# A change to a kernel

A Trainium2 kernel in raw Bass. Each change is traced through the code before it is run; then its result is given, and at the end why.

## The inputs

From the reference program:

~~~python
kernel_name = 'mk_lm_tower_d1_tok_ids256_r4_b7be50'
~~~

The reference program's inputs, by name, type and shape:

~~~text
x: int32 [2, 2048]
L0_tok_ple_table: float32 [32000, 512]
L0_attn_ln_g: float32 [64]
L0_attn_ln_b: float32 [64]
L0_attn_in_w: float32 [256, 64]
L0_attn_conv_w: float32 [128, 4]
L0_attn_conv_b: float32 [128]
L0_attn_out_w: float32 [64, 256]
L0_attn_f_in_w: float32 [256, 128]
L0_attn_f_conv_w: float32 [128, 4]
L0_attn_f_conv_b: float32 [128]
L0_attn_f_xproj_w: float32 [40, 128]
L0_attn_f_dt_w: float32 [128, 8]
L0_attn_f_dt_b: float32 [128]
L0_attn_f_Alog: float32 [128, 16]
L0_attn_f_D: float32 [128]
L0_attn_f_out_w: float32 [128, 128]
L0_attn_b_in_w: float32 [256, 128]
L0_attn_b_conv_w: float32 [128, 4]
L0_attn_b_conv_b: float32 [128]
L0_attn_b_xproj_w: float32 [40, 128]
L0_attn_b_dt_w: float32 [128, 8]
L0_attn_b_dt_b: float32 [128]
L0_attn_b_Alog: float32 [128, 16]
L0_attn_b_D: float32 [128]
L0_attn_b_out_w: float32 [128, 128]
L0_ffn_router_w: float32 [32, 64]
L0_ffn_router_b: float32 [32]
L0_ffn_W1: float32 [32, 64, 16]
L0_ffn_b1: float32 [32, 16]
L0_ffn_W2: float32 [32, 16, 64]
L0_ffn_b2: float32 [32, 64]
~~~

## The kernel

This version passes the check below. Parts that the changes do not touch are left out, as marked.

~~~python
from contextlib import ExitStack
import numpy as np
import concourse.bass as bass
from concourse import mybir
from concourse.alu_op_type import AluOpType as ALU
ACT = mybir.ActivationFunctionType
F32 = mybir.dt.float32
BF16 = mybir.dt.bfloat16
I32 = mybir.dt.int32
AX = mybir.AxisListType.X
P = 128
T = 512
NQ = 4
NR = 4
BIG = float(2.0 ** 120)
EPS = 1e-5
class Chain:
    def __init__(self, eng, sem):
        self.eng, self.sem, self.k = eng, sem, 0
    def mark(self, ins):
        ins.then_inc(self.sem, 1)
        self.k += 1
    def wait(self):
        self.eng.wait_ge(self.sem, self.k)
    def step(self, ins):
        self.mark(ins)
        self.wait()
def build(nc, ins, out):
# ... lines 29 to 31 left out
    DM = ins["L0_attn_ln_g"].shape[0]
# ... lines 33 to 35 left out
    E, _, H = ins["L0_ffn_W1"].shape
# ... lines 37 to 43 left out
    NBLK = E * H // P
# ... lines 45 to 75 left out
    dve_nth, pool_nth = {}, {}
# ... lines 77 to 92 left out
    with ExitStack() as ctx:
# ... lines 94 to 96 left out
        def sem(name):
            if name not in sems:
                sems[name] = ctx.enter_context(nc.semaphore(name))
            return sems[name]
        def wait(eng, name, value):
            if value > 0:
                eng.wait_ge(sem(name), value)
        ps = ctx.enter_context(nc.psum_tensor("ps", [P, 8, T], F32))
# ... lines 105 to 107 left out
        ident = sb("ident", [P, P])
# ... lines 109 to 115 left out
        XR = DM + E + 1
# ... lines 117 to 119 left out
        negA = sb("negA", [P, 2, NQ, NR])
        dt_b = sb("dt_b", [P, 2])
# ... lines 122 to 124 left out
        w1 = sb("w1", [XR, NBLK, P])
# ... lines 126 to 128 left out
        rank = sb("rank", [P, E])
# ... lines 130 to 133 left out
        ranki = sb("ranki", [P, E], I32)
# ... lines 135 to 139 left out
        st = sb("st", [P, NR, NQ, T])
        dtS = sb("dtS", [P, 2, NQ, T])
        duS = sb("duS", [P, 2, NQ, T])
        repB = sb("repB", [P, 2, 2, T])
        repC = sb("repC", [P, 2, NR, T])
        v_ = sb("v_", [P, T])
        e_ = sb("e_", [P, T])
        l_ = sb("l_", [P, T])
        dt = sb("dt", [P, T])
        du = sb("du", [P, T])
        bc_sb = sb("bc_sb", [2 * NS, T])
        ga = sb("ga", [P, T])
# ... lines 152 to 158 left out
        xfT = sb("xfT", [XR, 2, T])
# ... lines 160 to 165 left out
        def carve(at, *shape, rows=P):
            n = int(np.prod(shape))
            v = staging[0:rows, at:at + n]
            if len(shape) > 1:
                names = "abcd"[:len(shape)]
                v = v.rearrange(f"p ({' '.join(names)}) -> p {' '.join(names)}",
                                **{k: s for k, s in zip(names, shape)})
            return v, at + n
        in_w, a = carve(0, 2, DM)
        conv_w, a = carve(a, 3, 4)
        dir_w, a = carve(a, 2, 2, P)
        taps, a = carve(a, 2, 2, DM)
        dir_taps, a = carve(a, 2, 4, P)
        xbc, a = carve(a, 2, P, rows=2 * NS)
        xdt, a = carve(a, 2, P, rows=R)
        dt_w, a = carve(a, 2, R)
        dskip, a = carve(a, 2)
        dir_ow, a = carve(a, 2, P)
        out_w, a = carve(a, 4 * DM, rows=DM)
        router_w, a = carve(a, DM, rows=E)
        alog, a = carve(a, 2, NQ, NS)
        idx_f, a = carve(a, P, rows=TILES)
        idx_g, a = carve(a, P, rows=TILES)
# ... lines 189 to 194 stand in the diff
        def conv_wT(d, k):
            return wT[:, 2 + 4 * d + k, :]
        Y, SHORT, PRE, ZED, LONG = 3, 4, 5, 6, 7
        BANKS = {12: (PRE, LONG, PRE, LONG), 13: (PRE, LONG, PRE, LONG), 14: (PRE, 0, 1, 2), 15: (0, 1, 2, Y)}
        def out_bank(u):
            return SHORT if u == UNITS - 1 else PRE if u in BANKS else LONG
        lg_ps = ps[:, ZED, 256:256 + TC * E].rearrange("p (t e) -> p t e", e=E)
        eq_ps = ps[:, ZED, 384:384 + TC * E].rearrange("p (t e) -> p t e", e=E)
# ... lines 203 to 215 left out
        def decay_bank(u, r, q):
            return ps[:, (NQ * NR * u + NQ * r + q) % 3, :]
# ... lines 218 to 260 left out
        def _(sp):
# ... lines 262 to 271 left out
            def store_dt(u):
                sp.wait_ge(sem("dt_ready"), u + 1)
                sp.dma_start(dt_dram[u], dt[:]).then_inc(sem("dt_in_dram"), 16)
            def store_du(u):
                sp.wait_ge(sem("du_ready"), u + 1)
                sp.dma_start(du_dram[u], du[:]).then_inc(sem("du_in_dram"), 16)
            def first_half(h):
                two = slice(2 * h, 2 * h + 2)
                sp.wait_ge(sem("dt_in_dram"), 16)
                for m in range(4):
                    sp.dma_start(dtS[32 * m:32 * m + 32, 0, two],
                                 dt_dram[0].rearrange("(q d) t -> d q t", d=32)[:, two]).then_inc(sem(f"dt_first_{h}"), 16)
                sp.wait_ge(sem("du_in_dram"), 16)
                for m in range(4):
                    sp.dma_start(duS[32 * m:32 * m + 32, 0, two],
                                 du_dram[0].rearrange("(q d) t -> d q t", d=32)[:, two]).then_inc(sem(f"du_first_{h}"), 16)
            def load_dt(u):
                wait(sp, "decay_ready", NQ * NR * (u - 1))
# ... lines 290 to 293 left out
            def load_du(u):
                if u >= 2:
                    sp.wait_ge(sem("dbu_dve"), dve_nth[u - 2, NR - 1])
                if u >= 3:
                    sp.wait_ge(sem("dbu_pool"), pool_nth[u - 2, on_pool(u - 2)[-1]])
                sp.wait_ge(sem("du_in_dram"), 16 * (u + 1))
# ... lines 300 to 314 left out
            def load_C(u):
                wait(sp, "hc_ready", NR * (u - 1))
# ... lines 317 to 360 left out
        def _(pool):
# ... lines 362 to 366 left out
            pool.affine_select(out=ident[:], in_=ident[:], compare_op=ALU.not_equal, fill=1.0, base=0,
                               pattern=[[-1, P]], channel_multiplier=1).then_inc(sem("ident_ready"), 1)
# ... lines 369 to 377 left out
            def dt_times_x(u):
                pool.wait_ge(sem("dt_ready"), u + 1)
                wait(pool, "du_in_dram", 16 * u)
                pool.wait_ge(sem("x_ready"), u + 1)
                pool.tensor_tensor(du[:], dt[:], x_of(u), ALU.mult).then_inc(sem("du_ready"), 1)
            def input_product(u, r):
                pool.wait_ge(sem(f"duS_in_{u % 2}"), spread(u))
                pool.wait_ge(sem(f"repB_in_{u % 2}"), spread(u))
                wait(pool, "folded", NR * (u - 1) + r + 1)
                row = repB[:, u % 2, on_pool(u).index(r), :].unsqueeze(1).broadcast_to([P, NQ, T])
                pool.tensor_tensor(st[:, r], duS[:, u % 2], row, ALU.mult).then_inc(sem("dbu_pool"), 1)
            def by_c(u, r):
                if r == 0:
                    pool.wait_ge(sem(f"repC_in_{u % 2}"), 64 * (u // 2 + 1))
                pool.wait_ge(sem("scanned"), scan_nth(u, r, NQ - 1))
# ... lines 393 to 395 left out
                pool.tensor_tensor(st[:, r], st[:, r], row, ALU.mult).then_inc(sem("hc_ready"), 1)
# ... lines 397 to 399 left out
            ch.step(pool.memset(maskf, 0.0))
            fill_where(maskf.rearrange("p n (e h) -> p n e h", h=H),
                       [[-(P // H), NBLK], [-1, P // H], [0, H]], 0, -BIG)
            pool.iota(ranki[:], pattern=[[-1, E]], base=E, channel_multiplier=0).then_inc(sem("consts"), 1)
# ... lines 404 to 411 left out
            pool.wait_ge(sem("x_ready"), 1)
            for t in range(TB, TB + 4):
                gather(t)
            for u in range(UNITS):
                if u:
                    by_c(u - 1, NR - 1)
# ... lines 418 to 426 stand in the diff
                by_c(u, 0)
                by_c(u, 1)
                if u + 1 < UNITS:
                    input_product(u + 1, 0)
# ... lines 431 to 437 left out
            for q in range(NQ - 1):
                pool.wait_ge(sem("scanned"), scan_nth(u, NR - 1, q))
                pool.tensor_tensor(st[:, NR - 1, q], st[:, NR - 1, q], repC[:, u % 2, NR - 1, :], ALU.mult) \
                    .then_inc(sem("hc_ready"), 1)
        @block.tensor
        def _(pe):
            pe.wait_ge(sem("ident_ready"), 1)
            pe.wait_ge(sem("ids_clamped"), 1)
            pe.transpose(ps[:, 7, 0:TILES], idx_f, ident[0:TILES, 0:TILES]).then_inc(sem("idx_ps"), 1)
# ... lines 447 to 461 left out
            def way_b_weights():
# ... lines 463 to 470 left out
                pe.wait_ge(sem("wT_copied"), 7)
                turn(2, 0, xbc[:, 1])
                turn(2, P, dt_w[:, 1]).then_inc(sem("wT_ps"), 1)
            def dt_weights(d, copies):
                pe.wait_ge(sem("wT_copied"), copies)
                pe.matmul(ps[:, 2 if d else PRE, 2 * P:3 * P], xdt[:, d], dt_wT[:, d], start=True, stop=True) \
                  .then_inc(sem("dtproj_ps"), 1)
            def turn_chunk(n):
                pe.wait_ge(sem("u2_ready"), n + 1)
                wait(pe, "uT_ready", 2 * n)
                if n >= CB:
                    pe.wait_ge(sem("gate_ready"), n if n > CB else CB - 1)
                if n == 3:
                    pe.wait_ge(sem("bc_in_sbuf"), 2)
                for t in range(TC):
                    mm = pe.transpose(ps[:, LONG, t * P:t * P + P], flat(u2d[:, t]), ident[:])
                mm.then_inc(sem("turned"), 1)
            def x_chunk(n, bank):
                pe.wait_ge(sem("uT_ready"), 2 * n + 2)
                wait(pe, "act_ready", n if n >= CB else min(n, 2))
# ... lines 491 to 497 stand in the diff
                    pe.wait_ge(sem("u_added"), CB)
                c = n % CB
                for s in range(2):
                    mm = pe.matmul(ps[:, bank, :], wT[:, s, :], uT[:, c * T + 3 - 2 * s:c * T + 3 - 2 * s + T],
                                   start=(s == 0), stop=(s == 1))
# ... lines 503 to 509 stand in the diff
                    pe.wait_ge(sem("act_ready"), CB + 1 if n == CB - 1 else n + 1)
                    pe.wait_ge(sem("gate_ready"), n)
                c = n % CB
                pe.matmul(ps[:, bank, :], gate_wT[:], uT[0:DM, c * T + 3:c * T + 3 + T],
                          start=True, stop=True).then_inc(sem("gate_ps"), 1)
            def conv(u, bank):
# ... lines 516 to 523 stand in the diff
                    mm = pe.matmul(ps[:, bank, :], conv_wT(way(u), k), act_at(u, 6 - k if way(u) else k),
                                   start=(k == 0), stop=(k == 3))
                mm.then_inc(sem("conv_ps"), 1)
            def zed(u, bank, at):
                wait(pe, "z_ready", u)
                if u == 0:
                    pe.wait_ge(sem("act_ready"), 4)
                    pe.wait_ge(sem("wT_late"), 1)
# ... lines 532 to 538 left out
            def pre(u):
                pe.wait_ge(sem("x_ready"), u + 1)
                wait(pe, "dt_ready", u)
                pe.wait_ge(sem("dtproj_ready"), min(u, 1) + 1)
                pe.matmul(ps[:, PRE, :], dtproj[:, way(u), :], x_of(u), start=True, stop=True) \
                  .then_inc(sem("pre_ps"), 1)
            def sum_dt(u):
                pe.wait_ge(sem("sp_c"), u + 1)
                pe.matmul(ps[:, PRE, :], ident[:], l_[:], start=True, stop=False)
                pe.matmul(ps[:, PRE, :], minus[:], e_[:], start=False, stop=False)
                pe.matmul(ps[:, PRE, :], ident[:], v_[:], start=False, stop=True).then_inc(sem("dt_ps"), 1)
            def bc(u):
                pe.wait_ge(sem("x_ready"), u + 1)
                if u >= 2:
                    pe.wait_ge(sem("dbu_dve"), dve_nth[u - 2, 1 if u > 2 else NR - 1])
                elif u:
                    pe.wait_ge(sem("uT_ready"), 6)
                else:
                    pe.wait_ge(sem("wT_late"), 1)
                pe.matmul(ps[0:2 * NS, LONG if u == 1 else SHORT, :], wT[:, 15, 2 * NS * way(u):2 * NS * way(u) + 2 * NS], x_of(u),
                          start=True, stop=True).then_inc(sem("bc_ps"), 1)
            def b_rows(u, r):
                if r == 0:
# ... lines 562 to 568 stand in the diff
                        pe.wait_ge(sem("bc_in_sbuf"), 3)
                elif r == 2:
                    if u:
                        pe.wait_ge(sem("gated"), u)
                    else:
                        pe.wait_ge(sem("dbu_dve"), dve_nth[u, 1])
                elif u:
                    pe.wait_ge(sem("x0_added"), u)
                else:
                    pe.wait_ge(sem("dbu_dve"), dve_nth[u, 2])
                pe.matmul(ps[:, SHORT, :], Bw[:, way(u), r, :], x_of(u), start=True, stop=True) \
                  .then_inc(sem("b_ps"), 1)
            def skip_product(u):
# ... lines 582 to 588 stand in the diff
                    pe.matmul(ps[:, Y, :], nought[:], flat(Bw[:, 0]),
                              start=start, stop=False, skip_group_check=True)
            def write_nought(n, bank):
                for _ in range(n):
                    pe.matmul(ps[:, bank, :], nought[:], nought[:].unsqueeze(1).broadcast_to([P, TC, P]),
                              start=True, stop=True)
            def sum_states(u, r):
                pe.wait_ge(sem("hc_ready"), NR * u + r + 1)
                for q in range(NQ):
                    mm = pe.matmul(ps[32 * q:32 * q + 32, Y, :], fold[:], st[:, r, q],
                                   start=False, stop=(r == NR - 1), skip_group_check=True)
                mm.then_inc(sem("folded"), 1)
            def way_out(u):
# ... lines 602 to 604 left out
                elif u + 1 < UNITS:
                    pe.wait_ge(sem("dbu_dve"), dve_nth[u + 1, 1])
                else:
                    pe.wait_ge(sem("dbu_dve"), dve_nth[u, NR - 1])
                pe.matmul(ps[:, SHORT, :], wT[:, 12 + way(u), :], z_of(u), start=True, stop=True) \
                  .then_inc(sem("way_out"), 1)
            def partial(u):
                pe.wait_ge(sem("gated"), u + 1)
                if is_unit(u + 1) and 2 in on_dve(u + 1):
                    pe.wait_ge(sem("dbu_dve"), dve_nth[u + 1, 2])
# ... lines 615 to 637 left out
            def turn_choice(u):
# ... lines 639 to 643 left out
                else:
                    pe.wait_ge(sem("gate_ready"), NCH)
# ... lines 646 to 648 left out
            def free_bank(u, k):
                m = nth(u)
                if u < UNITS - 2:
                    if k == 0 and u == QUICK[0]:
                        pe.wait_ge(sem("dt_ready"), UNITS)
# ... lines 654 to 662 left out
                elif u < UNITS - 1:
                    if k == 0:
                        pe.wait_ge(sem("fin_ready"), m)
                    else:
                        pe.wait_ge(sem("scanned"), scan_nth(UNITS - 1, NR - 1, NQ - 1))
# ... lines 668 to 671 left out
            def hidden(u, k):
# ... lines 673 to 681 left out
                pe.matmul(ps[:, bank, :], w1[:, k, :], xfT_of(u), start=True, stop=True) \
                  .then_inc(sem("hidden_ps"), 1)
            def experts_out(u):
# ... lines 685 to 688 left out
                for k in range(NBLK + 1):
# ... lines 690 to 693 left out
                    for h in range(2):
                        half = slice(h * T // 2, (h + 1) * T // 2)
                        w, src = (w2[:, k, :], hid[:, k, half]) if k < NBLK else (b2[:], ohT[:, half])
                        mm = pe.matmul(ps[DM * h:DM * h + DM, bank, 0:T // 2], w, src, start=(k == 0),
                                       stop=(k == NBLK), skip_group_check=True)
                mm.then_inc(sem("moe_ps"), 1)
            def turn_back(u):
                pe.wait_ge(sem("moe_relu"), nth(u) + 1)
                for g in range(TC // 2):
# ... lines 703 to 708 stand in the diff
            turn_chunk(0)
            dt_weights(1, 9)
            write_nought(1, 0)
            x_chunk(0, 1)
            write_nought(1, 0)
            conv(0, 1)
# ... lines 715 to 738 stand in the diff
            pre(2)
            sum_states(0, 1)
            bc(2)
            b_rows(1, 1)
            sum_dt(2)
            for u in range(1, UNITS):
# ... lines 745 to 749 left out
                if 1 < u < UNITS:
                    b_rows(u, 1)
                if is_unit(u - 1):
                    add_nought(1)
# ... lines 754 to 826 left out
            for q in range(NQ):
                if q == 2:
                    logits(before)
                if q < NQ - 1:
                    pe.wait_ge(sem("hc_ready"), NR * UNITS + q)
# ... lines 832 to 854 left out
        def _(sc):
# ... lines 856 to 865 left out
            def decay_rates(d):
                sc.wait_ge(sem(f"way_in_{d}"), WAY[d])
                for m in range(4):
                    rows = slice(32 * m, 32 * m + 32)
                    sc.activation(negA[rows, d], alog[rows, d].rearrange("p q (r m) -> p q r m", m=4)[:, :, :, m],
                                  ACT.Exp).then_inc(sem("expA"), 1)
            def out_of_psum(dst, src, name="wT_copied"):
                sc.activation(dst, src, ACT.Copy).then_inc(sem(name), 1)
# ... lines 874 to 876 left out
            def rsqrt(n):
                w = 2 * TC if n < NCH else TC
                sc.wait_ge(sem("ln_var"), n + 1)
                sc.activation(lnr(n, 0, w), stat(n, 8, w), ACT.Ln).then_inc(sem("ln_log"), 1)
                sc.wait_ge(sem("ln_log"), n + 1)
                sc.activation(lnr(n, 1, w), lnr(n, 0, w), ACT.Exp, scale=-0.5).then_inc(sem("ln_rsqrt"), 1)
            def uT_chunk(n):
                sc.wait_ge(sem("turned"), n + 1)
                if n >= CB:
                    sc.wait_ge(sem("gate_ps"), n - CB + 1)
                at = (n % CB) * T
                for h in range(2):
                    rows = slice(DM * h, DM * h + DM)
                    sc.activation(uT[rows, at + 3 + h:at + 3 + h + T], ps[rows, LONG, :], ACT.Identity,
                                  scale=ln_g[rows, 0:1], bias=ln_b[rows, 0:1]).then_inc(sem("uT_ready"), 1)
            def act_silu(n, bank):
                sc.wait_ge(sem("x_ps"), n + 1)
                at = 3 + (n % CB) * T
                sc.activation(act[:, n // CB, at:at + T], ps[:, bank, :], ACT.Silu, bias=conv_b[:, 0:1]) \
                  .then_inc(sem("act_ready"), 1)
            def gate_silu(n, bank):
                sc.wait_ge(sem("gate_ps"), n + 1)
                sc.activation(gate[:, n * T:n * T + T], ps[:, bank, :], ACT.Silu).then_inc(sem("gate_ready"), 1)
            def conv_silu(u, bank):
                if u >= 4:
                    sc.wait_ge(sem("folded"), NR * (u - 4) + 1)
                    sc.wait_ge(sem("dbu_dve"), dve_nth[u - 4, NR - 1])
                sc.wait_ge(sem("conv_ps"), u + 1)
                sc.activation(x_of(u), ps[:, bank, :], ACT.Silu, bias=conv_b[:, 1 + way(u):2 + way(u)]) \
                  .then_inc(sem("x_ready"), 1)
# ... lines 907 to 911 left out
            def softplus_in(u):
                d = way(u)
                sc.wait_ge(sem("pre_ps"), u + 1)
                wait(sc, "dt_ready", u)
                sc.activation(v_[:], ps[:, PRE, :], ACT.Relu, bias=dt_b[:, d:d + 1]).then_inc(sem("sp_a"), 1)
                sc.activation(e_[:], ps[:, PRE, :], ACT.Abs, bias=dt_b[:, d:d + 1]).then_inc(sem("sp_a"), 1)
            def softplus_exp(u):
                sc.wait_ge(sem("sp_a"), 2 * u + 2)
                sc.activation(e_[:], e_[:], ACT.Exp, scale=-1.0).then_inc(sem("sp_e"), 1)
            def softplus_plus1(u):
                sc.wait_ge(sem("sp_e"), u + 1)
                sc.activation(ps[:, PRE, :], e_[:], ACT.Identity, bias=1.0).then_inc(sem("sp_w"), 1)
            def softplus_ln(u):
                sc.wait_ge(sem("sp_w"), u + 1)
                sc.activation(l_[:], ps[:, PRE, :], ACT.Ln).then_inc(sem("sp_l"), 1)
            def dt_out(u):
                sc.wait_ge(sem("dt_ps"), u)
                wait(sc, "dt_in_dram", 16 * u)
                sc.wait_ge(sem("du_ready"), u)
                sc.activation(dt[:], ps[:, PRE, :], ACT.Copy).then_inc(sem("dt_ready"), 1)
            def bc_out(u):
                sc.wait_ge(sem("bc_ps"), u + 1)
# ... lines 934 to 942 stand in the diff
                              scale=negA[:, way(u), q, r:r + 1]).then_inc(sem("decay_ready"), 1)
            def keep_last(u, r):
                if carries(u):
                    sc.wait_ge(sem("scanned"), scan_nth(u, r, NQ - 1))
                    sc.activation(carry[:, r, :], st[:, r, :, 0 if way(u) else T - 1], ACT.Copy) \
                      .then_inc(sem("carried"), 1)
            def new_x(u):
                sc.wait_ge(sem("attn_ps"), u + 1)
                sc.activation(x0_of(tile0(u)), ps[:, SHORT, 0:TC * DM].rearrange("p (t d) -> p t d", d=DM), ACT.Copy) \
                  .then_inc(sem("x0_added"), 1)
            def normed_out(u):
                sc.wait_ge(sem("xfT_ps"), nth(u) + 1)
                for h in range(2):
                    sc.activation(
                        xfT_of(u)[0:DM, :].rearrange("p (g h t) -> p g h t", h=2, t=P)[:, :, h],
                        ps[DM * h:DM * h + DM, ZED, 0:T // 2].rearrange("p (g t) -> p g t", t=P),
                        ACT.Copy).then_inc(sem("xfT_ready"), 1)
            def choice_mask(u):
                sc.wait_ge(sem("choice_ps"), nth(u) + 1)
                sc.activation(xfT_of(u)[DM:DM + E, :], ps[0:E, LONG, :], ACT.Identity, scale=-1.0, bias=1.0) \
                  .then_inc(sem("choiceT"), 1)
            def choice_rows(u):
                wait(sc, "moe_ps", nth(u))
                sc.activation(ohT[:], ps[0:E, LONG, :], ACT.Copy).then_inc(sem("choiceT"), 1)
# ... lines 967 to 969 left out
            def hidden_relu(u, k):
# ... lines 971 to 973 left out
                sc.activation(hid[:, k, :], ps[:, BANKS[u][k] if u in BANKS else LONG, :], ACT.Relu,
                              bias=b1[:, k:k + 1]).then_inc(sem("hidden"), 1)
# ... lines 976 to 1088 left out
            out_of_psum(dtproj[:, 0, :], ps[:, PRE, 2 * P:3 * P], "dtproj_ready")
# ... lines 1090 to 1093 left out
            uT_chunk(0)
            silu_tables()
            act_silu(0, 1)
            sc.wait_ge(sem("dtproj_ps"), 2)
            out_of_psum(dtproj[:, 1, :], ps[:, 2, 2 * P:3 * P], "dtproj_ready")
# ... lines 1099 to 1150 stand in the diff
                    softplus_exp(2)
                    softplus_plus1(2)
# ... lines 1153 to 1159 stand in the diff
                for p in range(NR * NQ):
                    decay(u, p // NQ, p % NQ)
                    between(u, p)
            last, before = UNITS - 1, UNITS - 2
            normed_out(before)
# ... lines 1165 to 1181 left out
        def _(dve):
# ... lines 1183 to 1185 left out
            ch.step(dve.tensor_scalar(idx_g, idx_f, 0.0, float(V), ALU.is_lt, ALU.mult))
            ch.step(dve.tensor_tensor(idx_g, idx_g, idx_f, ALU.add))
            ch.step(dve.tensor_scalar(idx_g, idx_g, 0.0, float(V - 1), ALU.max, ALU.min))
            dve.tensor_scalar(idx_f, idx_g, float(HID // DM), float(SLICE), ALU.mult, ALU.add) \
               .then_inc(sem("ids_clamped"), 1)
            dve.wait_ge(sem("idx_ps"), 1)
            dve.tensor_copy(idx[:], ps[:, 7, 0:TILES]).then_inc(sem("idx_ready"), 1)
            ch.mark(dve.memset(act[:, :, 0:3], 0.0))
            ch.mark(dve.memset(act[:, :, PADW - 3:PADW], 0.0))
            ch.wait()
# ... lines 1196 to 1201 stand in the diff
                                          conv_w[:, 0, k:k + 1], None, ALU.mult))
            ch.wait()
            dve.memset(lnrs[:], 0.0).then_inc(sem("taps_ready"), 1)
            def way_taps(d):
                dve.wait_ge(sem(f"way_in_{d}"), WAY[d])
                for k in range(4):
                    ch.mark(dve.tensor_scalar(dir_taps[:, d, k, :], dir_w[:, d, 0, :],
                                              conv_w[:, 1 + d, k:k + 1], None, ALU.mult))
                ch.wait()
                dve.tensor_scalar(skip[:, d, :], ident[:], dskip[:, d:d + 1], None, ALU.mult) \
                   .then_inc(sem("taps_ready"), 1)
            def wide(ap):
                return ap.unsqueeze(2).broadcast_to([P, TC, DM])
            def norm_sum(n, src):
                ch.wait()
                ch.mark(dve.tensor_reduce(stat(n, 0, TC), src, AX, ALU.add))
            def norm_centre(n, src):
                ch.wait()
                dve.scalar_tensor_tensor(xc[:, n % 2], wide(stat(n, 0, TC)), -1.0 / DM, src, ALU.mult, ALU.add) \
                   .then_inc(sem("centred"), 1)
            def norm_var(n):
                dve.wait_ge(sem("squared"), n + 1)
                ch.step(dve.tensor_reduce(stat(n, 4, TC), sq[:], AX, ALU.add))
                if n < NCH:
                    ch.step(dve.tensor_scalar(stat(n, 8 + TC, TC), stat(n, 4, TC), (1.0 + EPS) / DM, EPS * EPS,
                                              ALU.mult, ALU.add))
                dve.tensor_scalar(stat(n, 8, TC), stat(n, 4, TC), 1.0 / DM, EPS, ALU.mult, ALU.add) \
                   .then_inc(sem("ln_var"), 1)
            def norm_newton(n):
                w = 2 * TC if n < NCH else TC
                dve.wait_ge(sem("ln_rsqrt"), n + 1)
                dve.wait_ge(sem("ln_var"), n + 1)
                r = lnr(n, 1, w)
                ch.step(dve.tensor_tensor(stat(n, 16, w), stat(n, 8, w), r, ALU.mult))
                ch.step(dve.tensor_tensor(stat(n, 16, w), stat(n, 16, w), r, ALU.mult))
                ch.step(dve.scalar_tensor_tensor(stat(n, 24, w), stat(n, 16, w), -3.0, r, ALU.add, ALU.mult))
            def scaled(n, dst, k):
                return dve.scalar_tensor_tensor(dst, xc[:, n % 2], -0.5, wide(stat(n, 24 + TC * k, TC)),
                                                ALU.mult, ALU.mult)
            u_ps = ps[:, ZED, 0:TC * DM].rearrange("p (t d) -> p t d", d=DM)
            def start_u2(n):
                wait(dve, "turned", n)
                ch.mark(scaled(n, u2d[:, :, 0, :], 1))
                ch.wait()
                scaled(n, u2d[:, :, 1, :], 1).then_inc(sem("u2_ready"), 1)
            def start_residual(n):
                wait(dve, "u_added", n)
                ch.step(scaled(n, u_ps, 0))
                src = x0_of(TC * n)
                dve.tensor_tensor(src, u_ps, src, ALU.add).then_inc(sem("u_added"), 1)
            def log1p_error(u):
                dve.wait_ge(sem("sp_l"), u + 1)
                dve.scalar_tensor_tensor(e_[:], ps[:, PRE, :], -1.0, e_[:], ALU.add, ALU.subtract) \
                   .then_inc(sem("sp_c"), 1)
            def way_b_out():
                dve.wait_ge(sem("wT_ps"), 5)
                ch.mark(dve.tensor_copy(flat(wT[:, 6:10, :]), ps[:, 3, :]))
                ch.mark(dve.tensor_copy(flat(wT[:, 12:15, :]), ps[:, 4, 0:3 * P]))
# ... lines 1260 to 1270 stand in the diff
            def rates(d):
                dve.wait_ge(sem("expA"), 4 * d + 4)
                ch.wait()
                dve.tensor_scalar(negA[:, d].rearrange("p q r -> p (q r)"), negA[:, d].rearrange("p q r -> p (q r)"),
                                  -1.0, None, ALU.mult).then_inc(sem("rates_ready"), 1)
            def begin_norm(n):
                dve.wait_ge(sem(f"gathered_{n}"), 16 * TC)
                norm_sum(n, x0_of(TC * n))
                norm_centre(n, x0_of(TC * n))
            way_taps(0)
            way_taps(1)
            begin_norm(0)
            norm_var(0)
            norm_newton(0)
# ... lines 1285 to 1287 left out
            dve.wait_ge(sem("wT_copied"), 9)
            for d in range(2):
                ch.mark(dve.tensor_copy(Bw[:, d].rearrange("p r (m k) -> p (r m) k", k=32),
                                        wT[:, 15, 2 * NS * d:2 * NS * d + NS].unsqueeze(2)
                                        .broadcast_to([P, NS, 32])))
            ch.wait()
# ... lines 1294 to 1323 stand in the diff
                dve.tensor_tensor(st[:, r], duS[:, u % 2], row, ALU.mult).then_inc(sem("dbu_dve"), 1)
            def scan(u, r, q):
                if q == 0:
                    if u == 0 and r == 0:
                        pass
                    elif r in on_dve(u):
                        dve.wait_ge(sem("dbu_dve"), dve_nth[u, r])
# ... lines 1331 to 1334 left out
                order = slice(None, None, -1) if way(u) else slice(None)
                first = zero[:, 0:1] if starts(u) else carry[:, r, q:q + 1]
                dve.wait_ge(sem("decay_ready"), scan_nth(u, r, q))
                dve.tensor_tensor_scan(st[:, r, q, order], decay_bank(u, r, q)[:, order], st[:, r, q, order],
                                       first, ALU.mult, ALU.add).then_inc(sem("scanned"), 1)
            def y_by_z(u):
                dve.wait_ge(sem("folded"), NR * u + NR)
                dve.wait_ge(sem("z_ready"), u + 1)
                dve.tensor_tensor(z_of(u), ps[:, Y, :], z_of(u), ALU.mult).then_inc(sem("yz_ready"), 1)
            def by_gate(u):
                at = tile0(u) * P
                dve.wait_ge(sem("way_out"), u + 1)
                wait(dve, "attn_ps", u)
                dve.tensor_tensor(ga[:], ps[:, SHORT, :], gate[:, at:at + T], ALU.mult).then_inc(sem("gated"), 1)
# ... lines 1349 to 1357 left out
            def first_best():
                ch.wait()
                ch.step(dve.tensor_tensor(eq_ps, eq_ps, rank[:].unsqueeze(1).broadcast_to([P, TC, E]), ALU.mult))
                ch.mark(dve.tensor_reduce(mx[:, 1], eq_ps, AX, ALU.max))
            def choice(u):
                wait(dve, "choice_ps", nth(u))
                ch.wait()
                dve.tensor_tensor(oh[:], eq_ps, mx[:, 1].unsqueeze(2).broadcast_to([P, TC, E]), ALU.is_equal) \
                   .then_inc(sem("choice_ready"), 1)
            def finish(u):
                m = nth(u)
                dve.wait_ge(sem("moe_turned"), m + 1)
                wait(dve, "out_done", 16 * m)
# ... lines 1371 to 1375 left out
            def norm_first(n, src):
# ... lines 1377 to 1379 left out
                else:
                    dve.wait_ge(sem("x0_added"), LASTS[n - NCH] + 1)
                    wait(dve, "choice_ready", n - NCH)
# ... lines 1383 to 1389 left out
            def between(u, p):
# ... lines 1391 to 1431 left out
                if p == 10:
                    if u - 1 in QUICK:
                        norm_var(NCH + nth(u - 1))
                if p == 11:
                    if 2 <= u <= CB + 1:
                        start_residual(CB + u - 2)
                    if is_unit(u):
                        input_product(u, 3)
                    if u - 1 in QUICK:
                        norm_newton(NCH + nth(u - 1))
# ... lines 1442 to 1447 left out
                    if norm_a(u) is not None:
                        norm_centre(norm_a(u), norm_source(u))
                if p == 15:
                    if u - 2 in ENDS:
# ... lines 1452 to 1485 stand in the diff
                for p in range(NR * NQ):
                    scan(u, p // NQ, p % NQ)
                    between(u, p)
            last, before = UNITS - 1, UNITS - 2
            dve.wait_ge(sem("scanned"), scan_nth(last, NR - 1, NQ - 1))
            dve.wait_ge(sem(f"repC_in_{last % 2}"), 64 * (last // 2 + 1))
            dve.tensor_tensor(st[:, NR - 1, NQ - 1], st[:, NR - 1, NQ - 1], repC[:, last % 2, NR - 1, :], ALU.mult) \
# ... lines 1493 to 1501 left out
            norm_var(NCH + nth(last))
            norm_newton(NCH + nth(last))
# ... lines 1504 to 1528 left out
~~~

## The check

Each version is built for the chip and then run in the instruction-level simulator with its race detector on. The run must end, and the outputs must be finite and agree with the reference within bounds. A version can fail by a data race, a semaphore race, a deadlock, NaN or inf, wrong values, a read of memory that it has not written, or a refusal by the build. The simulator fills memory that was never written with NaN and refuses most reads of bytes that still belong to an earlier tile.

## Change 1, to the kernel above

~~~diff
--- before.py
+++ after.py
@@ -189,6 +189,7 @@
         dt_wT, a = carve(a, 2, P, rows=R)
         assert a <= 2 * NQ * T
         maskf, a = carve(3 * NQ * T, NBLK, P, rows=E)
+        sel, a = carve(a, NQ, P)
         assert a <= NR * NQ * T
         def flat(ap):
             return ap.rearrange("p a b -> p (a b)")
@@ -418,9 +419,10 @@
                 if u == 1:
                     dt_times_x(2)
                 if u == 0:
-                    pool.wait_ge(sem("dt_first_1"), 64)
+                    pool.wait_ge(sem("du_in_dram"), 16)
                     for t in range(TB + 4, TB + 12):
                         gather(t)
+                    pool.wait_ge(sem("du_spread"), NQ)
                     dt_times_x(1)
                 if 2 in on_pool(u):
                     input_product(u, 2)
@@ -491,7 +493,8 @@
                 if n == 0:
                     pe.wait_ge(sem("wT_copied"), 7)
                 if n == 1:
-                    pe.wait_ge(sem("x_ready"), 1)
+                    pe.wait_ge(sem("abs_first"), 1)
+                    pe.wait_ge(sem("sp_a"), 2)
                 if n == 2:
                     pe.wait_ge(sem("uT_ready"), 8)
                 if n == 3:
@@ -503,7 +506,7 @@
                 mm.then_inc(sem("x_ps"), 1)
             def gate_chunk(n, bank):
                 if n == 0:
-                    pe.wait_ge(sem("wT_copied"), 7)
+                    pe.wait_ge(sem("dt_ready"), 2)
                 elif n == 1:
                     pe.wait_ge(sem("x_ready"), 4)
                 else:
@@ -516,8 +519,8 @@
                 pe.wait_ge(sem("act_ready"), CB * batch(u) + (CB if way(u) else chunk(u) + 1))
                 if bank == PRE:
                     pe.wait_ge(sem("dt_ready"), u)
-                elif u == 1:
-                    pe.wait_ge(sem("dtproj_ready"), 2)
+                    if u == 2:
+                        pe.wait_ge(sem("gate_ready"), 1)
                 elif u == 3:
                     pe.wait_ge(sem("act_ready"), 3)
                 for k in range(4):
@@ -562,7 +565,7 @@
                     pe.wait_ge(sem("bc_in_sbuf"), 1)
                     pe.wait_ge(sem("rows_ready"), 1)
                 elif r == 1 and u == 0:
-                    pe.wait_ge(sem("dbu_dve"), dve_nth[u, 0])
+                    pe.wait_ge(sem("b_first"), 1)
                 elif r == 1:
                     pe.wait_ge(sem("dbu_dve"), dve_nth[u - 1, NR - 1])
                     if u == 1:
@@ -582,7 +585,7 @@
                 if u:
                     pe.wait_ge(sem("yz_ready"), u)
                 else:
-                    pe.wait_ge(sem("wT_late"), 1)
+                    pe.wait_ge(sem("dbu_dve"), dve_nth[u, 0])
                 pe.matmul(ps[:, Y, :], skip[:, way(u), :], x_of(u), start=True, stop=False, skip_group_check=True)
             def add_nought(n, start=False):
                 for _ in range(n):
@@ -703,6 +706,21 @@
                     mm = pe.transpose(ps[:, out_bank(u), T // 2 + g * P:T // 2 + g * P + P], moeT[:, g * P:g * P + P],
                                       ident[:])
                 mm.then_inc(sem("moe_turned"), 1)
+            def spread_dt(q):
+                pe.wait_ge(sem("dt_ready"), 1)
+                if q == 0:
+                    pe.wait_ge(sem("sel_ready"), 1)
+                    pe.wait_ge(sem("dtproj_ready"), 2)
+                if q == NQ - 1:
+                    pe.wait_ge(sem("scanned"), 1)
+                pe.matmul(ps[:, q % 3, :], sel[:, q], dt[:], start=True, stop=True).then_inc(sem("dt_spread"), 1)
+            def spread_du(q):
+                pe.wait_ge(sem("du_ready"), 1)
+                if q:
+                    pe.wait_ge(sem("dbu_first"), q)
+                else:
+                    pe.wait_ge(sem("wT_late"), 1)
+                pe.matmul(ps[:, Y, :], sel[:, q], du[:], start=True, stop=True).then_inc(sem("du_spread"), 1)
             dt_weights(0, 7)
             way_b_weights()
             write_nought(1, 0)
@@ -715,24 +733,32 @@
             pre(0)
             bc(0)
             write_nought(2, 0)
+            b_rows(0, 0)
+            spread_dt(0)
+            spread_du(0)
+            spread_dt(1)
             turn_chunk(1)
-            gate_chunk(0, 0)
-            b_rows(0, 0)
-            x_chunk(1, 1)
+            spread_dt(2)
+            spread_du(1)
+            x_chunk(1, PRE)
+            spread_du(2)
+            spread_dt(3)
             turn_chunk(2)
-            conv(1, 2)
+            spread_du(3)
+            b_rows(0, 1)
+            conv(1, PRE)
             pre(1)
             bc(1)
             skip_product(0)
-            add_nought(3)
+            add_nought(1)
             turn_chunk(3)
-            b_rows(0, 1)
+            b_rows(0, 2)
             sum_dt(1)
             x_chunk(2, LONG)
-            b_rows(0, 2)
+            gate_chunk(0, PRE)
+            b_rows(0, 3)
             x_chunk(3, ZED)
             conv(2, PRE)
-            b_rows(0, 3)
             sum_states(0, 0)
             zed(0, ZED, 0)
             conv(3, LONG)
@@ -934,9 +960,9 @@
                 wait(sc, "bc_in_dram", 16 * u)
                 sc.activation(bc_sb[:], ps[0:2 * NS, LONG if u == 1 else SHORT, :], ACT.Copy).then_inc(sem("bc_in_sbuf"), 1)
             def decay(u, r, q):
-                if u == 0 and r == 0:
+                if u == 0 and r == 1:
                     sc.wait_ge(sem(f"dt_first_{q // 2}"), 64)
-                elif r == 0 and q == 0:
+                elif u and r == 0 and q == 0:
                     sc.wait_ge(sem(f"dtS_in_{u % 2}"), spread(u))
                 wait(sc, "scanned", scan_nth(u, r, q) - 3)
                 sc.activation(decay_bank(u, r, q), dtS[:, u % 2, q], ACT.Exp,
@@ -1099,52 +1125,63 @@
             squares(1)
             conv_silu(0, 1)
             exp_ln_tables()
+            sc.wait_ge(sem("pre_ps"), 1)
+            sc.activation(e_[:], ps[:, PRE, :], ACT.Abs, bias=dt_b[:, 0:1]).then_inc(sem("abs_first"), 1)
+            sc.wait_ge(sem("abs_first"), 1)
+            sc.activation(e_[:], e_[:], ACT.Exp, scale=-1.0).then_inc(sem("sp_e"), 1)
+            sc.wait_ge(sem("sp_w"), 1)
+            sc.activation(l_[:], dt[:], ACT.Ln).then_inc(sem("sp_l"), 1)
+            bc_out(0)
             squares(2)
             rsqrt(1)
-            softplus_in(0)
-            softplus_exp(0)
-            softplus_plus1(0)
-            softplus_ln(0)
+            sc.wait_ge(sem("b_ps"), 1)
+            sc.activation(ga[:], ps[:, SHORT, :], ACT.Copy).then_inc(sem("b_first"), 1)
+            sc.wait_ge(sem("rates_ready"), 1)
+            def first_decay(q):
+                sc.wait_ge(sem("dt_spread"), q + 1)
+                sc.activation(decay_bank(0, 0, q), ps[:, q % 3, :], ACT.Exp, scale=negA[:, 0, q, 0:1]) \
+                  .then_inc(sem("decay_ready"), 1)
+            first_decay(0)
+            first_decay(1)
+            uT_chunk(1)
             rsqrt(2)
-            bc_out(0)
+            first_decay(2)
             decay_rates(1)
-            uT_chunk(1)
+            first_decay(3)
             silu_tables()
-            gate_silu(0, 0)
-            act_silu(1, 1)
+            act_silu(1, PRE)
             uT_chunk(2)
             squares(3)
-            conv_silu(1, 2)
+            conv_silu(1, PRE)
             exp_ln_tables()
             rsqrt(3)
-            sc.wait_ge(sem("rates_ready"), 1)
             def first_unit(p):
-                if p == 1:
+                if p == 4:
                     softplus_in(1)
+                    softplus_exp(1)
+                if p == 5:
+                    softplus_plus1(1)
+                    softplus_ln(1)
+                if p == 6:
+                    keep_last(0, 0)
                     bc_out(1)
-                if p == 2:
-                    softplus_exp(1)
-                    softplus_plus1(1)
-                if p == 3:
-                    softplus_ln(1)
+                if p == 7:
                     uT_chunk(3)
-                if p == 5:
-                    keep_last(0, 0)
+                if p == 9:
                     dt_out(1)
-                if p == 6:
                     silu_tables()
                     act_silu(2, LONG)
+                    gate_silu(0, PRE)
                     act_silu(3, ZED)
                     exp_ln_tables()
-                if p == 9:
+                if p == 10:
                     keep_last(0, 1)
-                if p == 11:
+                if p == 13:
                     silu_tables()
                     conv_silu(2, PRE)
                     z_silu(0, ZED)
                     conv_silu(3, LONG)
                     exp_ln_tables()
-                if p == 13:
                     keep_last(0, 2)
                     softplus_in(2)
                 if p == 14:
@@ -1153,7 +1190,7 @@
                 if p == 15:
                     softplus_ln(2)
                     bc_out(2)
-            for p in range(NR * NQ):
+            for p in range(NQ, NR * NQ):
                 decay(0, p // NQ, p % NQ)
                 first_unit(p)
             for u in range(1, UNITS):
@@ -1196,6 +1233,10 @@
             ch.mark(dve.memset(nought[:], 0.0))
             ch.wait()
             dve.memset(uT[:, 0:4], 0.0).then_inc(sem("pads_ready"), 1)
+            dve.wait_ge(sem("ident_ready"), 1)
+            dve.tensor_copy(sel.rearrange("p q (m d) -> p q m d", d=32),
+                            ident[:].rearrange("p (q d) -> p q d", d=32).unsqueeze(2).broadcast_to([P, NQ, 4, 32])) \
+               .then_inc(sem("sel_ready"), 1)
             dve.wait_ge(sem("first_in"), FIRST)
             for k in range(4):
                 ch.mark(dve.tensor_scalar(taps[:, (3 - k) // 2, (3 - k) % 2, :], in_w[:, 0, :],
@@ -1260,11 +1301,15 @@
                 ch.wait()
                 dve.tensor_copy(wT[:, 11, :], ps[:, 4, 3 * P:4 * P]).then_inc(sem("wT_late"), 1)
             def first_softplus():
-                log1p_error(0)
+                dve.wait_ge(sem("sp_e"), 1)
+                dve.tensor_scalar(dt[:], e_[:], 1.0, None, ALU.add).then_inc(sem("sp_w"), 1)
+                dve.wait_ge(sem("sp_w"), 1)
+                dve.scalar_tensor_tensor(e_[:], dt[:], -1.0, e_[:], ALU.add, ALU.subtract).then_inc(sem("sp_c"), 1)
                 dve.wait_ge(sem("sp_c"), 1)
-                dve.tensor_tensor(l_[:], l_[:], e_[:], ALU.subtract).then_inc(sem("sp_log1p"), 1)
+                dve.tensor_tensor(v_[:], v_[:], e_[:], ALU.subtract).then_inc(sem("sp_log1p"), 1)
                 dve.wait_ge(sem("sp_log1p"), 1)
-                dve.tensor_tensor(dt[:], v_[:], l_[:], ALU.add).then_inc(sem("dt_ready"), 1)
+                dve.wait_ge(sem("sp_l"), 1)
+                dve.tensor_tensor(dt[:], l_[:], v_[:], ALU.add).then_inc(sem("dt_ready"), 1)
                 dve.wait_ge(sem("dt_ready"), 1)
                 dve.wait_ge(sem("x_ready"), 1)
                 dve.tensor_tensor(du[:], dt[:], x_of(0), ALU.mult).then_inc(sem("du_ready"), 1)
@@ -1294,30 +1339,29 @@
             dve.memset(zero[:], 0.0).then_inc(sem("rows_ready"), 1)
             rates(0)
             begin_norm(1)
-            norm_var(1)
-            begin_norm(2)
             ch.mark(dve.tensor_scalar(minus[:], ident[:], -1.0, None, ALU.mult))
-            ch.mark(dve.memset(xfT[DM:XR], 1.0))
             ch.mark(dve.memset(w1[XR - 1:XR], 0.0))
             ch.mark(dve.memset(router_wT[DM:DM + E, :], 0.0))
+            dve.wait_ge(sem("consts"), 1)
+            ch.mark(dve.tensor_copy(rank[:], ranki[:]))
+            ch.mark(dve.tensor_copy(w1[DM:DM + E], maskf))
+            norm_var(1)
+            ch.mark(dve.memset(xfT[DM:XR], 1.0))
+            begin_norm(2)
+            dve.wait_ge(sem("abs_first"), 1)
+            dve.tensor_scalar(v_[:], ps[:, PRE, :], dt_b[:, 0:1], 0.0, ALU.add, ALU.max).then_inc(sem("sp_a"), 2)
+            dve.wait_ge(sem("sp_a"), 2)
+            first_softplus()
             norm_newton(1)
             start_u2(1)
             start_residual(1)
             norm_var(2)
-            first_softplus()
-            norm_newton(2)
-            start_u2(2)
-            start_residual(2)
-            begin_norm(3)
-            norm_var(3)
-            rates(1)
-            dve.wait_ge(sem("consts"), 1)
-            ch.mark(dve.tensor_copy(rank[:], ranki[:]))
-            ch.mark(dve.tensor_copy(w1[DM:DM + E], maskf))
-            ch.wait()
             def input_product(u, r):
                 if u:
                     dve.wait_ge(sem(f"duS_in_{u % 2}"), spread(u))
+                else:
+                    dve.wait_ge(sem("du_first_0"), 64)
+                    dve.wait_ge(sem("du_first_1"), 64)
                 dve.wait_ge(sem("b_ps"), dve_nth[u, r])
                 wait(dve, "folded", NR * (u - 1) + r + 1)
                 row = ps[:, SHORT, :].unsqueeze(1).broadcast_to([P, NQ, T])
@@ -1452,34 +1496,40 @@
                         finish(ENDS[u - 2])
                     if u - 2 in QUICK:
                         finish(u - 2)
-            def first_product(h):
-                two = slice(2 * h, 2 * h + 2)
-                dve.wait_ge(sem(f"du_first_{h}"), 64)
-                dve.wait_ge(sem("b_ps"), dve_nth[0, 0])
-                if h == 0:
+            def first_product(q):
+                dve.wait_ge(sem("du_spread"), q + 1)
+                if q == 0:
+                    dve.wait_ge(sem("b_first"), 1)
                     dve.wait_ge(sem("dtproj_ready"), 2)
                     dve.wait_ge(sem("wT_copied"), 9)
-                dve.tensor_tensor(st[:, 0, two], duS[:, 0, two], ps[:, SHORT, :].unsqueeze(1).broadcast_to([P, 2, T]),
-                                  ALU.mult).then_inc(sem("dbu_dve" if h else "dbu_first"), 1)
-                dve.wait_ge(sem("dbu_dve" if h else "dbu_first"), 1)
+                done = ("dbu_first", q + 1) if q < NQ - 1 else ("dbu_dve", 1)
+                dve.tensor_tensor(st[:, 0, q], ps[:, Y, :], ga[:], ALU.mult).then_inc(sem(done[0]), 1)
+                dve.wait_ge(sem(done[0]), done[1])
             def first_unit(p):
                 if p == 0:
+                    norm_newton(2)
+                    start_u2(2)
+                if p == 1:
+                    start_residual(2)
+                    begin_norm(3)
+                if p == 3:
+                    rates(1)
+                    norm_var(3)
+                    input_product(0, 1)
+                if p == 4:
                     norm_newton(3)
                     start_u2(3)
-                if p == 2:
+                if p == 5:
                     log1p_error(1)
                     start_residual(3)
-                if p == 3:
-                    input_product(0, 1)
-                if p == 5:
                     input_product(0, 2)
-                if p == 8:
+                if p == 9:
                     input_product(0, 3)
                 if p == 15:
                     log1p_error(2)
             for p in range(NR * NQ):
-                if p in (0, 2):
-                    first_product(p // 2)
+                if p < NQ:
+                    first_product(p)
                 scan(0, p // NQ, p % NQ)
                 first_unit(p)
             for u in range(1, UNITS):
~~~

### Trace

1. Hunks in order.
 - `sel` is carved after `maskf` in staging.
 - Pool's unit-0 waits become `du_in_dram` and `du_spread`.
 - `x_chunk(1)` moves to PRE behind `abs_first` and `sp_a`.
 - `gate_chunk(0)` moves to PRE behind `dt_ready` 2, and `conv` waits change.
 - `b_rows(0,1)` waits `b_first`, and `skip_product(0)` waits `dbu_dve`.
 - New `spread_dt` (banks 0..2) and `spread_du` (bank Y); PE is reordered.
 - `decay` drops unit 0, r 0 in favour of `first_decay`; ACT is reordered.
 - DVE builds `sel`, takes over much of the first softplus, and `first_product` goes per q through Y and `ga`.

2. Space for `sel`. `maskf` starts at 3*4*512 = 6144. `BANKS` lists four blocks; with NBLK 4 it ends at 6656 and `sel` at 7168, under 8192. These bytes are `st[:, 3]`. Their next writer is `input_product(0, 3)` at DVE p 9. The last PE reader is `spread_du(3)`, and DVE has met `du_spread` 4 at p 3. Closed.

3. Value of `sel`. `sel[p,q,32m+d] = ident[p,32q+d]`, so the matmul gives row 32m+d the value `dt[32q+d]`. This is the layout that `first_half` writes by DMA. DVE waits `ident_ready` before the copy, PE waits `sel_ready` before the first use. Output is 512 fp32, one bank. Values agree.

4. First softplus. ACT: Abs to `e_`, exp in place behind `abs_first`. DVE: `v_ = max(ps + dt_b, 0)` after `abs_first`, so ACT and DVE never read PRE together. `dt = 1+e` raises `sp_w`; ACT takes Ln of `dt`; DVE forms the error (dt-1)-e in `e_`, subtracts it from `v_`, waits `sp_l` 1, then overwrites `dt`. Each same-engine dependence has its wait (`sp_a` 2, `sp_w` 1, `sp_c` 1, `sp_log1p` 1), as the Trainium skill's VectorE page demands for a same-engine read after write. `dt_b` on DVE has no DMA wait of its own in this hunk, but `abs_first` follows an ACT instruction that reads the same column. Result: ln(1+e) - err + relu, the same formula.

5. Counts. `sp_a` gets 2 from DVE, then 2 from `softplus_in(1)`; `softplus_exp(1)` waits 4. `pre(1)` follows `x_chunk(1)`, which waits `sp_a` 2, so the increments are ordered. `sp_e`, `sp_w`, `sp_l`, `sp_c` each end unit 0 at 1. An increment of 2 from a compute instruction is unusual; the Trainium skill's overview says compute semaphores step by 1, though nothing printed shows a refusal. This stays a residual risk.

6. Banks of `spread_dt`. Bank 0: `write_nought` precedes on PE. Bank 1: `conv_silu(0,1)` is read before `pre(0)`, hence before `dt_ready`. Bank 2: `dtproj_ready` 2. q 3 reuses bank 0 after `scanned` 1. `first_decay(q)` reads and writes the same bank in place, after `dt_spread` q+1. `decay(0,1,0)` has index 4, bank 1, waits `scanned` 2: free. `decay_ready` totals 4+12 = 16.

7. Bank Y. The way-b copy of bank 3 is closed by `wT_late` 1. `spread_du(q)` waits `dbu_first` q, so 1, 2, 3 match the reads of `first_product`. `skip_product(0)` waits `dbu_dve` 1, the fourth read. `first_product` takes one PSUM input and `ga` in SBUF: legal. `b_rows(0,1)` overwrites SHORT after `b_first`; `b_rows(0,2)` waits `dbu_dve` 2 and `b_rows(0,3)` waits 3.

8. Does `first_product` now overwrite staging that ACT still reads? `rates(1)` moved from before it to p 3, and `decay_rates(1)` reads `alog` after `first_decay(2)`. With DM 64, NS 16 and small R: 128+12+512+256+1024 = 1932, then xbc 2188, xdt 2444, dt_w, dskip about 2462, dir_ow 2718, out_w 2974, router_w 3038. So `alog` lies from about 3038 to 3166, inside `st[:, 1]` (2048..4095). The first writer there is `input_product(0, 1)`, which comes after `rates(1)` with its wait `expA` 8. No overlap with `st[:, 0]`.

9. Reuse of `dt`, `du`. `dt_out(1)` waits `dt_ps` 1, which PE raises after `spread_dt(3)`; matmuls complete in order. Pool's `dt_times_x(1)` waits `du_spread` 4 and `du_in_dram` 16. The lost `dt_first_1` wait guarded no bytes visible in print: gathers go to later tiles. `input_product(0, r)` regains `du_first_0/1`.

10. PRE. `x_chunk(1)`, read by `act_silu(1)`; `conv(1)` waits `act_ready` 2 and `dt_ready` 1; `pre(1)` after `x_ready` 2; `sum_dt(1)` after `sp_c` 2; `gate_chunk(0)` after `dt_ready` 2; `conv(2)` after `gate_ready` 1. The removed `wT_copied` 7 is held already by `x_chunk(0)`. ACT runs `gate_silu(0, PRE)` between `act_silu(2)` and `act_silu(3)`, in PE order.

11. Deadlock, opening. PE through `spread_dt(1)` needs `dt_ready`, whose DVE chain needs only `squares(1)`, gathers, `consts`, and ACT's Abs, exp, Ln. `turn_chunk(1)` needs `u2_ready` 2, so `ln_rsqrt` 2; ACT issues `rsqrt(1)` before `b_first`. `rsqrt(2)` needs `norm_var(2)`, issued before the p loop. p 0: `norm_newton(2)` is met. `spread_du(3)` needs `dbu_first` 3, so DVE p 2, which needs scans 0 and 1 (`decay_ready` 2) first: met.

12. Deadlock, middle and end. DVE p 3 needs `decay_ready` 4 and `squared` 4; ACT's `squares(3)` needs `turned` 3 before it, and `u2_ready` 3 came at p 0. ACT p 7 waits `scanned` 5: DVE p 4, whose `norm_newton(3)` follows `rsqrt(3)`. DVE p 5 needs `sp_l` 2 (ACT p 5) and `b_ps` 3, behind `bc_in_sbuf` 2 (ACT p 6, `scanned` 4). ACT p 9 waits `scanned` 7, then `dt_ps` 1. DVE p 9 needs `b_ps` 4, behind `dt_ready` 2. ACT p 13 waits `scanned` 11, and `sum_states(0,0)` needs Pool's `by_c(0,0)`, behind `dt_ready` 2. No cycle. `bc_out(1)` now follows decays that need `dt_first_1`; SP's order is left out, so this cannot be checked.

13. Marks. `minus`, `rank`, `w1` are marked, and `begin_norm(2)` starts with `ch.wait()`, before any `sp_c`. ACT tables: Abs, exp, Ln and decays lie in the exp/ln phases, gate Silu in a Silu phase.

14. Weighing. No fault was found on any printed line. The riskiest new access is the per-q overwrite of Y and `st[:, 0]`, closed by `dbu_first` q and by `alog` lying past 2048. What remains is the increment of 2 and SP's hidden order. The forecast is a pass.

Verdict before the run: it passes the check (chance of passing: 81 in 100).

### Result

The version passed the check.

## Why change 1 passed

A near version failed with a data race:

~~~text
PsumBankConflict: PSUM bank conflict (core 0): DVE READ(ps) and the earlier Activation READ(ps) both use PSUM bank 5, partitions 0-31, and nothing orders them: the earlier instruction is Activation instruction #41 and engine DVE is only synchronized with Activation instructions through #40.
Prior Instruction I-2597 : ACT Activation wait:S[pre_ps]>=1 out=[dt.float32@e__set:[[512, 128], [1, 512]]] in=[dt.float32@ps_set+2560:[[4096, 128], [1, 512]], dt.float32@dt_b_set:[[2, 128], [1, 1]], 1, 0] func=ActivationFunctionType.Abs  update:S[abs_first]++1
[cut]
~~~

From that version to this one:

~~~diff
--- before.py
+++ after.py
@@ -494,6 +494,6 @@
                     pe.wait_ge(sem("wT_copied"), 7)
                 if n == 1:
-                    pe.wait_ge(sem("sp_l"), 1)
-                    pe.wait_ge(sem("sp_c"), 1)
+                    pe.wait_ge(sem("abs_first"), 1)
+                    pe.wait_ge(sem("sp_a"), 2)
                 if n == 2:
                     pe.wait_ge(sem("uT_ready"), 8)
@@ -1130,7 +1130,6 @@
             sc.wait_ge(sem("abs_first"), 1)
             sc.activation(e_[:], e_[:], ACT.Exp, scale=-1.0).then_inc(sem("sp_e"), 1)
-            sc.wait_ge(sem("sp_a"), 2)
-            softplus_plus1(0)
-            softplus_ln(0)
+            sc.wait_ge(sem("sp_w"), 1)
+            sc.activation(l_[:], dt[:], ACT.Ln).then_inc(sem("sp_l"), 1)
             bc_out(0)
             squares(2)
@@ -1303,7 +1302,8 @@
                 dve.tensor_copy(wT[:, 11, :], ps[:, 4, 3 * P:4 * P]).then_inc(sem("wT_late"), 1)
             def first_softplus():
+                dve.wait_ge(sem("sp_e"), 1)
+                dve.tensor_scalar(dt[:], e_[:], 1.0, None, ALU.add).then_inc(sem("sp_w"), 1)
                 dve.wait_ge(sem("sp_w"), 1)
-                dve.scalar_tensor_tensor(e_[:], ps[:, PRE, :], -1.0, e_[:], ALU.add, ALU.subtract) \
-                   .then_inc(sem("sp_c"), 1)
+                dve.scalar_tensor_tensor(e_[:], dt[:], -1.0, e_[:], ALU.add, ALU.subtract).then_inc(sem("sp_c"), 1)
                 dve.wait_ge(sem("sp_c"), 1)
                 dve.tensor_tensor(v_[:], v_[:], e_[:], ALU.subtract).then_inc(sem("sp_log1p"), 1)
@@ -1349,5 +1349,5 @@
             ch.mark(dve.memset(xfT[DM:XR], 1.0))
             begin_norm(2)
-            dve.wait_ge(sem("pre_ps"), 1)
+            dve.wait_ge(sem("abs_first"), 1)
             dve.tensor_scalar(v_[:], ps[:, PRE, :], dt_b[:, 0:1], 0.0, ALU.add, ALU.max).then_inc(sem("sp_a"), 2)
             dve.wait_ge(sem("sp_a"), 2)
~~~

The easiest place to break is bank 5 (`PRE`) after `pre(0)`. Two engines now read it: ACT takes Abs into `e_`, and DVE forms `v_[:]` with `dve.tensor_scalar(v_[:], ps[:, PRE, :], dt_b[:, 0:1], 0.0, ALU.add, ALU.max)`. The line that keeps them apart is `dve.wait_ge(sem("abs_first"), 1)`, because the Abs instruction itself raises `abs_first` on completion.

In the near version DVE waited for `pre_ps` 1 instead, the same event the ACT instruction waits for (`wait:S[pre_ps]>=1`). Both reads could then start together. The message names exactly this pair: a DVE READ of `ps` and Activation instruction #41, Abs, which updates `abs_first`, with DVE synchronised only through #40.

The deciding rule is in the message (two engines, one bank, same partitions, nothing orders them) and in the Trainium skill's PSUM page, which counts reads against reads and measured ScalarE-read with VectorE-read raising `PSUM_COLLISION`.

PE's next write to the bank, `x_chunk(1, PRE)`, is held by `abs_first` 1 and `sp_a` 2, so both readers are done. The later steps take `1+e` from `dt` in SBUF.

The trace in hindsight. The forecast was right. Step 4 decided it: "`v_ = max(ps + dt_b, 0)` after `abs_first`, so ACT and DVE never read PRE together", the point on which the near version failed. Step 14 ranked the overwrite of Y and `st[:, 0]` as riskiest; those waits hold too.

Step 11 is false in "whose DVE chain needs only `squares(1)`, gathers, `consts`, and ACT's Abs, exp, Ln": `dve.wait_ge(sem("wT_copied"), 9)` and `rates(0)`, which waits `expA` 4, also stand before `first_softplus()`. The conclusion stands.

The pass settles, for the builder and simulator only, the `sp_a` increment of 2 (step 5) and SP's hidden order (step 12). Step 8 assumed a small R, step 9 rested on what print shows of the gathers. The increment of 2 on a chip: not run.

To carry over. When part of a PSUM read moves from ScalarE to VectorE, check that the second reader waits on the first reader's completion, not only on the matmul's semaphore, since two reads of one bank and quadrant conflict as well.
